# Attention-gated residual, layer normalisation, and top-two routed experts with shared expert

A Trainium2 kernel in raw Bass, and a series of changes to it. Each change is traced through the code, then its result is given.

The kernel first processes 16 row tiles of attention, residual and normalisation, writing normalised rows to `xn_rows` and residual rows to `out`. It then runs 55 jobs: 16 apply the shared expert to whole tiles, and 39 apply routed experts to rows gathered by the pool queue, whose results are added into `out`. Weights pass through the three chunks of `stage` and are split into a high part and a bf16 low part, which the tensor engine multiplies in three groups of matmuls. Each engine has its own program, and most tile buffers rotate over two or four slots. Counting semaphores order the engines, with one DMA semaphore per slot for the rotating loads and stores.

## The inputs

The reference program's inputs, by name, type and shape:

~~~text
x: float32 [4, 512, 512]
ctx_512: float32 [4, 512, 128]
mask_SxS2_bk1: bool [512, 512]
mask_BxS2_bf0: bool [4, 512]
L0_xattn_Wq: float32 [128, 128]
L0_xattn_bq: float32 [128]
L0_xattn_Wk: float32 [128, 128]
L0_xattn_bk: float32 [128]
L0_ffn_router_w: float32 [512, 8]
L0_ffn_gate_up_w: float32 [8, 512, 512]
L0_ffn_down_w: float32 [8, 256, 512]
L0_ffn_shared_gate_w: float32 [512, 256]
L0_ffn_shared_up_w: float32 [512, 256]
L0_ffn_shared_down_w: float32 [256, 512]
~~~

## The kernel

This version passes the check below. Parts that the changes do not touch are left out, as marked.

~~~python
import numpy as np
import concourse.bass as bass
from concourse import mybir
from contextlib import ExitStack
P = 128
B, S, D, H = 4, 512, 512, 128
T = B * S
TILES = T // P
RT = S // P
KC = D // P
E, K, I = 8, 2, 256
IC = I // P
SHARED = 0
LATE = E // 2 + 2
CH = 2
ROUTED = (K * T + E * (P - 1)) // P
JOBS = TILES + ROUTED
EPS = 1e-5
SCALING = float(H) ** -0.5
BIG = 3e38
MASKED = -1e30
LAG = 2
HEAD = RT + LAG
LOOP_END = B - 1
SCRATCH = 2048
SLOTS = 4
def build(nc, x, ctx, mask, kpad, wq, bq, wk, bk, router_w, gate_up_w, down_w, sg_w, su_w, sd_w, out):
    f32r = mybir.dt.float32r
    f32, bf16, i32, u8 = mybir.dt.float32, mybir.dt.bfloat16, mybir.dt.int32, mybir.dt.uint8
    ALU, ACT, X = mybir.AluOpType, mybir.ActivationFunctionType, mybir.AxisListType.X
    x_t = x.rearrange("b (r p) d -> (b r) p d", p=P)
    out_t = out.rearrange("(t p) d -> t p d", p=P)
    xn_dram = nc.dram_tensor("xn_rows", (T, D), f32, kind="Internal").ap()
    xn_t = xn_dram.rearrange("(t p) d -> t p d", p=P)
    stack = ExitStack()
    with stack:
        def sb(name, shape, dt=f32):
            return stack.enter_context(nc.sbuf_tensor(name, shape, dt))
        def sem(name):
            return stack.enter_context(nc.semaphore(name))
        def sems(name, n=SLOTS):
            return [sem(f"{name}{i}") for i in range(n)]
        LN = E + 1 - LATE
        under = ExitStack()
        def u(name, shape, dt=f32):
            return under.enter_context(nc.sbuf_tensor(name, shape, dt))
# ... lines 47 to 113 left out
        NG = ROUTED + 1
        spare = [0]
        def old(name_, shape):
            n = int(np.prod(shape[1:]))
            at, spare[0] = spare[0], spare[0] + n
            letters = "abc"[:len(shape) - 1]
            return pens[:].rearrange("p r s -> p (r s)").bitcast(f32)[:, at:at + n].rearrange(
                f"p ({' '.join(letters)}) -> p {' '.join(letters)}", **dict(zip(letters[1:], shape[2:])))
        G = old("G", [P, K * TILES, NG])
# ... lines 123 to 145 left out
        OB = qkT[:].rearrange("p (c j) -> p c j", j=P)
        R = stage[:].rearrange("p s c d -> p (s c d)")[:, 0:K * TILES * 2 * ROUTED].rearrange(
# ... lines 148 to 153 left out
        bank = [stack.enter_context(nc.psum_tensor(f"bank{i}", [P, 512], f32)) for i in range(8)]
# ... lines 155 to 165 left out
        ld_ctx, ld_small, ld_mask, ld_rw = sem("ld_ctx"), sem("ld_small"), sem("ld_mask"), sem("ld_rw")
        ld_x, st_x2, st_xn = sems("ld_x"), sems("st_x2"), sems("st_xn")
        ld_xg, ld_x2, st_y = sems("ld_xg"), sems("ld_x2"), sems("st_y")
        gt_xg, add_y = sems("gt_xg"), sems("add_y")
        st_trash = sem("st_trash")
        ld_st = sems("ld_st", 3)
        hi_s, lo_s = sem("hi_s"), sem("lo_s")
        c_pool = sem("c_pool")
        c_zero = sem("c_zero")
# ... lines 175 to 183 left out
        xnT_ps, xnT_ready, logit_ps = sem("xnT_ps"), sem("xnT_ready"), sem("logit_ps")
        jxT_ps, xhi_s, xbf_s, xlo_s, g_ps, silu_s, h_s, hT_ps, hhi_s, hbf_s, hlo_s, y_ps, y_s = (
            sem("jxT_ps"), sem("xhi_s"), sem("xbf_s"), sem("xlo_s"), sem("g_ps"), sem("silu_s"), sem("h_s"),
            sem("hT_ps"), sem("hhi_s"), sem("hbf_s"), sem("hlo_s"), sem("y_ps"), sem("y_s"))
        lg_s, top_s, pexp_s, oh_s, rank_ps, rank_s, map_ps, map_s, table_s = (
            sem("lg_s"), sem("top_s"), sem("pexp_s"), sem("oh_s"), sem("rank_ps"), sem("rank_s"),
            sem("map_ps"), sem("map_s"), sem("table_s"))
        consts_s, prob_s, G_s, R_s, OB_s = sem("consts_s"), sem("prob_s"), sem("G_s"), sem("R_s"), sem("OB_s")
        rsum_s, rsraw_s = sem("rsum_s"), sem("rsraw_s")
# ... lines 193 to 196 left out
        def shift(q, r, by):
            return q + (r + by) // SLOTS, (r + by) % SLOTS
        def before(engine, value):
            if not isinstance(value, int):
                value = engine.snap(engine.to_reg(value))
                engine.wait_ge(c_pool, 1)
            return value
        def num(q, r):
            return SLOTS * q + r
        J0 = TILES // SLOTS
        def early(q):
            return isinstance(q, int) and q < 0
        def third(pair, place, i):
            return pair[0][:, place, CH * i:CH * (i + 1), :] if i < 2 else pair[1][:, place]
        gu_src = gate_up_w.rearrange("e (k p) f -> e p k f", p=P)
        dn_src = down_w.rearrange("e (k p) d -> e p k d", p=P)
        def chunk_number(expert, i):
            return 3 * (expert + 1) + i
        def stage_weights(engine, expert, i):
            c = chunk_number(expert, i)
            engine.wait_ge(hi_s, c - 2)
            engine.wait_ge(lo_s, c - 2)
            src = gu_src[expert, :, CH * i:CH * (i + 1), :] if i < 2 else dn_src[expert]
            for a in range(CH):
                engine.dma_start(stage[:, i, a, :], src[:, a, :]).then_inc(ld_st[i], 16)
        @block.sync
        def _(sp):
            sp.dma_start(wqk[:, 0, :], wq).then_inc(ld_small, 16)
            sp.dma_start(wqk[:, 1, :], wk).then_inc(ld_small, 16)
            sp.dma_start(bqk[:, 0:1], bq.rearrange("(p o) -> p o", o=1)).then_inc(ld_small, 16)
            sp.dma_start(bqk[:, 1:2], bk.rearrange("(p o) -> p o", o=1)).then_inc(ld_small, 16)
            sp.dma_start(ctx_in[:], ctx.rearrange("b (r p) h -> p (b r) h", p=P)).then_inc(ld_ctx, 16)
            for r in range(SLOTS):
                sp.dma_start(xin[:, r, :], x_t[r]).then_inc(ld_x[r], 16)
            sp.dma_start(rw[:], router_w.rearrange("(k p) e -> p k e", p=P)).then_inc(ld_rw, 16)
            for i in range(2):
                for half, w in enumerate((sg_w, su_w)):
                    sp.dma_start(stage[:, i, :, half * I:(half + 1) * I],
                                 w.rearrange("(k p) f -> p k f", p=P)[:, CH * i:CH * (i + 1), :]).then_inc(ld_st[i], 16)
            sp.dma_start(stage[:, 2, 0, :], sd_w.rearrange("(k p) d -> p k d", p=P)[:, 0, :]).then_inc(ld_st[2], 16)
            sp.dma_start(stage[:, 2, 1, :], sd_w.rearrange("(k p) d -> p k d", p=P)[:, 1, :]).then_inc(ld_st[2], 16)
            def weights(expert, i):
                stage_weights(sp, expert, i)
            def attention_io(q, r, last=False):
                t = num(q, r)
                sp.wait_ge(x2_s, t + 1)
                sp.dma_start(out_t[t], x2[:, r, :]).then_inc(st_x2[r], 16)
                if not last:
                    sp.dma_start(xin[:, r, :], x_t[t + SLOTS]).then_inc(ld_x[r], 16)
                sp.wait_ge(xn_s, t + 1)
                sp.dma_start(xn_t[t], xn[:, r, :]).then_inc(st_xn[r], 16)
            for i in range(3):
                weights(0, i)
            with sp.Fori(0, B - 1) as b:
                for r in range(RT):
                    attention_io(b, r)
                    if r < 3:
                        weights(b + 1, r)
            for r in range(RT):
                attention_io(B - 1, r, last=True)
                if r < 3:
                    weights(B, r)
            def shared_load(q, r):
                n = num(q, r)
                if isinstance(q, int) and q == 0:
                    sp.wait_ge(st_x2[r], 16 * B)
                else:
                    sp.wait_ge(y_s, n - SLOTS + 1)
                    sp.wait_ge(jxT_ps, n - SLOTS + 1)
                sp.wait_ge(st_xn[r], 16 * B)
                sp.dma_start(xg[:, r, :], xn_t[n]).then_inc(ld_xg[r], 16)
                sp.dma_start(x2[:, r, :], out_t[n]).then_inc(ld_x2[r], 16)
            def shared_store(q, r):
                n = num(q, r)
                sp.wait_ge(y_s, n + 1)
                sp.dma_start(out_t[n], y[:, r, :]).then_inc(st_y[r], 16)
            for r in range(SLOTS):
                shared_load(0, r)
            with sp.Fori(0, J0 - 1) as q:
                for r in range(SLOTS):
                    shared_store(q, r)
                    shared_load(q + 1, r)
            for r in range(SLOTS):
                shared_store(J0 - 1, r)
        @block.gpsimd
        def _(pool):
            steps = [0]
            def then(ins):
                steps[0] += 1
                ins.then_inc(pool_step, 1)
                pool.wait_ge(pool_step, steps[0])
            g = nc.gpsimd
            then(g.memset(ident[:], 0.0))
            then(g.affine_select(out=ident[:], in_=ident[:], compare_op=ALU.not_equal, fill=1.0, base=0,
                                 pattern=[[-1, P]], channel_multiplier=1))
            g.memset(ones[:], 1.0)
# ... lines 293 to 295 left out
            g.dma_start(out_t[TILES], zeros).then_inc(st_trash, 16)
            pool.wait_ge(ld_mask, 32)
            g.tensor_scalar(mask_pen, mask_in[:], MASKED, None, ALU.mult).then_inc(pen_ready0, 1)
            g.tensor_scalar(kpad_pen, kpad_in[:], MASKED, None, ALU.mult).then_inc(pen_ready0, 1)
            pool.wait_ge(pen_ready0, 2)
            def penalty(q, r):
                if not (isinstance(q, int) and q == 0):
                    pool.wait_ge(max_s, before(pool, num(q, r) - SLOTS + 1))
                g.tensor_tensor(pen[:, r, :], mask_pen[:, r, :], kpad_pen[:, q, :], ALU.add).then_inc(pen_s, 1)
            def inv_std(q, r, stat_s, mv, ve, ve_s, rstd, rstd_s):
                t = num(q, r)
                pool.wait_ge(stat_s, before(pool, t + 1))
                g.tensor_scalar(ve[:, r:r + 1], mv[:, r, 1:2], EPS, None, ALU.add).then_inc(ve_s, 1)
                pool.wait_ge(ve_s, before(pool, t + 1))
                g.tensor_tensor(rstd[:, r:r + 1], ve[:, r:r + 1], mhalf[:], ALU.pow).then_inc(rstd_s, 1)
            def low_part(place, i, c):
                pool.wait_ge(hi_s, before(pool, c + 1))
                g.tensor_tensor(third((gu_lo, dn_lo), place, i), stage[:, i],
                                third((gu_hi, dn_hi), place, i).bitcast(f32), ALU.subtract).then_inc(lo_s, 1)
            def step(q, r, first=False, last=False):
                if not last:
                    nq, nr = shift(q, r, 1)
                    inv_std(nq, nr, xstat, mv1, ve1, ve1_s, rstd1, rstd1_s)
                    penalty(nq, nr)
                if not first:
                    pq, pr = shift(q, r, -1)
                    inv_std(pq, pr, mv2_s, mv2, ve2, ve2_s, rstd2, rstd2_s)
                if r < 3:
                    low_part(q + 1, r, chunk_number(q, r))
            inv_std(0, 0, xstat, mv1, ve1, ve1_s, rstd1, rstd1_s)
            penalty(0, 0)
            for i in range(3):
                low_part(SHARED, i, i)
            step(0, 0, first=True)
            for r in range(1, RT):
                step(0, r)
            with pool.Fori(1, B - 1) as b:
                for r in range(RT):
                    step(b, r)
# ... lines 335 to 337 left out
            def iota(dst, pattern, base_, mult):
                return g.iota(dst, pattern=pattern, base=base_, channel_multiplier=mult,
                              allow_small_or_imprecise_dtypes=True)
            pool.wait_ge(max_s, TILES)
            g.memset(jprob[:, 0:TILES], 1.0)
            g.memset(jexpert[:, 0:TILES], SHARED)
            iota(idx8, [[0, TILES], [-1, E]], E, 0).then_inc(first_table, 1)
            iota(k128, [[0, E], [P, TILES]], 0, 0)
            iota(a128[:], [[P, NG]], 1, 0)
            iota(tok1[:], [[0, K], [P, TILES]], 1, 1)
            iota(iota1[:], [[1, P]], 1, 0)
            iota(pidx[:], [[0, 1]], T + 1, 1)
            then(g.memset(triangle[:], 1.0))
            g.affine_select(out=triangle[:], in_=triangle[:], compare_op=ALU.is_gt, fill=0.0, base=0,
                            pattern=[[1, P]], channel_multiplier=-1).then_inc(consts_s, 1)
            for i in range(3):
                low_part(B + 1, i, chunk_number(B, i))
            pool.wait_ge(G_s, 1)
            pool.wait_ge(prob_s, 1)
            pool.wait_ge(lo_s, chunk_number(B, 2) + 1)
            then(g.tensor_tensor(R[:, :, 0], G[:, :, 0:ROUTED], G[:, :, 1:NG], ALU.subtract))
            then(g.tensor_tensor(R[:, :, 1], R[:, :, 0],
                                 prob[:].rearrange("p k t -> p (k t)").unsqueeze(2).to_broadcast([P, K * TILES, ROUTED]),
                                 ALU.mult))
            g.tensor_tensor(R[:, :, 0], R[:, :, 0],
                            tok1[:].rearrange("p k t -> p (k t)").unsqueeze(2).to_broadcast([P, K * TILES, ROUTED]),
                            ALU.mult).then_inc(R_s, 1)
            pool.wait_ge(table_s, 1)
            def gather(q, r):
                n = num(q, r)
                pool.wait_ge(jxT_ps, before(pool, n - SLOTS + 1))
                g.tensor_copy(gidx[:, r, :], jgather[:, bass.ds(n - TILES, 1)]).then_inc(gidx_s, 1)
                pool.wait_ge(gidx_s, before(pool, n - TILES + 1))
                g.indirect_dma_start(
                    out=xg[:, r, :], out_offset=None, in_=xn_dram,
                    in_offset=bass.IndirectOffsetOnAxis(ap=gidx[:, r, :], axis=0),
                    bounds_check=T - 1).then_inc(gt_xg[r], 16)
            def scatter(q, r, after_scatter=True):
                n = num(q, r)
                g.tensor_copy(sidx[:, r, :], jscatter[:, bass.ds(n - TILES, 1)]).then_inc(sidx_s, 1)
                pool.wait_ge(sidx_s, before(pool, n - TILES + 1))
                pool.wait_ge(y_s, before(pool, n + 1))
                if after_scatter:
                    pq, pr = shift(q, r, -1)
                    pool.wait_ge(add_y[pr], before(pool, 16 * (pq - J0 + 1)))
                g.indirect_dma_start(
                    out=out, out_offset=bass.IndirectOffsetOnAxis(ap=sidx[:, r, :], axis=0),
                    in_=y[:, r, :], in_offset=None, bounds_check=T + P - 1, compute_op=ALU.add).then_inc(add_y[r], 16)
            for r in range(SLOTS):
                gather(J0, r)
            for r in range(SLOTS):
                pool.wait_ge(st_y[r], 16 * J0)
            pool.wait_ge(st_trash, 16)
            QL = ROUTED // SLOTS
            for r in range(SLOTS):
                scatter(J0, r, after_scatter=(r > 0))
                gather(J0 + 1, r)
            with pool.Fori(J0 + 1, J0 + QL - 1) as q:
                for r in range(SLOTS):
                    scatter(q, r)
                    gather(q + 1, r)
            for r in range(SLOTS):
                scatter(J0 + QL - 1, r)
                if r < ROUTED % SLOTS:
                    gather(J0 + QL, r)
            for r in range(ROUTED % SLOTS):
                scatter(J0 + QL, r)
            for r in range(SLOTS):
                pool.wait_ge(add_y[r], 16 * (QL + (1 if r < ROUTED % SLOTS else 0)))
        @block.scalar
        def _(act):
# ... lines 409 to 417 left out
            for b in range(B):
                act.wait_ge(ctxT_ps, b + 1)
                a.copy(ctxT[:, b % 2, :], ps_ctxT[:]).then_inc(ctxT_ready, 1)
                for w, dst in enumerate((qT, kT)):
                    act.wait_ge(proj_ps, 2 * b + w + 1)
                    a.activation(dst[:, b * S:(b + 1) * S], ps_proj[w][:], ACT.Identity, bias=bqk[:, w:w + 1],
                                 scale=SCALING if w == 0 else 1.0).then_inc(proj_ready, 1)
            def q_copy(q, r):
                t = num(q, r)
                if not (isinstance(q, int) and q == 0):
                    act.wait_ge(score_ps, t - SLOTS + 1)
                a.copy(q_tile[:, r, :], qT[:, bass.ds(P * t, P)]).then_inc(q_ready, 1)
            def expo(q, r):
                t = num(q, r)
                act.wait_ge(nbias_s, t + 1)
                a.activation(sc[:, r, :], sc[:, r, :], ACT.Exp, bias=nbias[:, r:r + 1], scale=rstd1[:, r:r + 1],
                             accum_out=rowsum[:, r:r + 1]).then_inc(exp_s, 1)
            def xnT_copy(q, r):
                t = num(q, r)
                act.wait_ge(xnT_ps, t + 1)
                a.copy(xT[:, r % 2].rearrange("p k t -> p (k t)"), ps_xnT[r % 2][:]).then_inc(xnT_ready, 1)
            def high_part(place, i, c, visit):
                act.wait_ge(ld_st[i], 32 * (visit + 1))
                a.copy(third((gu_hi, dn_hi), place, i), stage[:, i]).then_inc(hi_s, 1)
            def step(q, r, drop_q=False):
                expo(q, r)
                tq, tr = shift(q, r, -2)
                if not early(tq):
                    xnT_copy(tq, tr)
                if not drop_q:
                    q_copy(*shift(q, r, 2))
                if r < 3:
                    high_part(q + 1, r, chunk_number(q, r), q + 1)
            act.wait_ge(proj_ready, 2 * B)
            act.wait_ge(st_trash, 16)
            q_copy(0, 0)
            q_copy(0, 1)
            for i in range(3):
                high_part(SHARED, i, i, 0)
            for t in range(HEAD):
                step(t // RT, t % RT)
            with act.Fori(1, LOOP_END) as b:
                for d in range(RT):
                    step(*shift(b, LAG, d))
# ... lines 462 to 467 left out
            def x_high(q, r):
                n = num(q, r)
                act.wait_ge(jxT_ps, n + 1)
                if not (isinstance(q, int) and n < 2):
                    act.wait_ge(g_ps, n - 1)
                bank_ = ps_xT[r % 2][:].rearrange("p (k t) -> p k t", k=KC)
                a.copy(x_hi[:, r % 2], bank_).then_inc(xhi_s, 1)
                a.copy(x_bf[:, r % 2], bank_).then_inc(xbf_s, 1)
            def h_high(q, r):
                n = num(q, r)
                act.wait_ge(hT_ps, n + 1)
                if not (isinstance(q, int) and n < 2):
                    act.wait_ge(y_ps, n - 1)
                bank_ = ps_hT[:, 0:I].rearrange("p (c t) -> p c t", c=IC)
                a.copy(h_hi[:, r % 2], bank_).then_inc(hhi_s, 1)
                a.copy(h_bf[:, r % 2], bank_).then_inc(hbf_s, 1)
            def silu(q, r):
                n = num(q, r)
                act.wait_ge(g_ps, n + 1)
                if not (isinstance(q, int) and n < 2):
                    act.wait_ge(hT_ps, n - 1)
                a.activation(h[:, r % 2, :], ps_g[r % 2][:, 0:I], ACT.Silu,
                             scale=jprob[:, bass.ds(n, 1)]).then_inc(silu_s, 1)
            def job_step(q, r, last=False):
                pq, pr = shift(q, r, -1)
                if not early(pq):
                    h_high(pq, pr)
                silu(q, r)
                if not last:
                    x_high(*shift(q, r, 1))
            act.wait_ge(first_table, 1)
            for r in range(SLOTS):
                act.wait_ge(st_xn[r], 16 * B)
            act.wait_ge(logit_ps, TILES)
            x_high(0, 0)
            act.wait_ge(top_s, 1)
            a.activation(pexp[:], top[:], ACT.Exp, scale=-1.0).then_inc(pexp_s, 1)
            for n in range(2):
                job_step(0, n)
                high_part(B + 1, n, chunk_number(B, n), B + 1)
            high_part(B + 1, 2, chunk_number(B, 2), B + 1)
            act.wait_ge(rank_ps, 1)
            a.copy(rank.rearrange("p a t e -> p (a t e)"), ps_rank[:, 0:2 * TILES * E]).then_inc(rank_s, 1)
            for n in range(2, 10):
                job_step(n // SLOTS, n % SLOTS)
            act.wait_ge(map_ps, 1)
            a.copy(amap[:].rearrange("p a j -> p (a j)"), ps_map[:, 0:2 * ROUTED]).then_inc(map_s, 1)
            for i in range(3):
                stage_weights(act, B + 1, i)
            for n in range(10, TILES):
                if n == TILES - 1:
                    act.wait_ge(table_s, 1)
                job_step(n // SLOTS, n % SLOTS)
                for c in range(2 * (n - 10), min(2 * (n - 10) + 2, 3 * LN)):
                    e, i = B + 1 + c // 3, c % 3
                    high_part(e + 1, i, chunk_number(e, i), e + 1)
                for c in range(2 * (n - 10) + 3, min(2 * (n - 10) + 5, 3 * LN)):
                    stage_weights(act, B + 1 + c // 3, c % 3)
            QF = JOBS // SLOTS
            with act.Fori(J0, QF) as q:
                for r in range(SLOTS):
                    job_step(q, r)
            for r in range(JOBS % SLOTS):
                job_step(QF, r, last=(r == JOBS % SLOTS - 1))
            h_high(QF, JOBS % SLOTS - 1)
        @block.vector
        def _(dve):
            v = nc.vector
            def x_stats(q, r):
                dve.wait_ge(ld_x[r], 16 * (q + 1))
                v.bn_stats(bn1[:, r, :], xin[:, r, :]).then_inc(bn1_s, 1)
            def x2_stats(q, r):
                dve.wait_ge(x2_s, num(q, r) + 1)
                v.bn_stats(bn2[:, r, :], x2[:, r, :]).then_inc(bn2_s, 1)
            def aggregate(q, r, bn, bn_s, mv, mv_s):
                dve.wait_ge(bn_s, before(dve, num(q, r) + 1))
                v.bn_aggr(mv[:, r, :], bn[:, r, :]).then_inc(mv_s, 1)
            def raw_scores(q, r):
                t = num(q, r)
                dve.wait_ge(score_ps, t + 1)
                dve.wait_ge(xstat, t + 1)
                v.scalar_tensor_tensor(sc[:, r, :], xin[:, r, :], mv1[:, r, 0:1], ps_score[r % 2][:],
                                       ALU.subtract, ALU.mult).then_inc(raw_s, 1)
            def mask_and_max(q, r):
                t = num(q, r)
                dve.wait_ge(raw_s, before(dve, t + 1))
                dve.wait_ge(pen_s, before(dve, t + 1))
                v.tensor_tensor_reduce(out=sc[:, r, :], in0=sc[:, r, :], in1=pen[:, r, :], scale=1.0, scalar=-BIG,
                                       op0=ALU.add, op1=ALU.max, accum_out=rowmax[:, r:r + 1]).then_inc(max_s, 1)
            def neg_max(q, r):
                t = num(q, r)
                dve.wait_ge(max_s, t + 1)
                dve.wait_ge(rstd1_s, t + 1)
                v.scalar_tensor_tensor(nbias[:, r:r + 1], rowmax[:, r:r + 1], -1.0, rstd1[:, r:r + 1],
                                       ALU.mult, ALU.mult).then_inc(nbias_s, 1)
            def kept_sum(q, r):
                dve.wait_ge(exp_s, num(q, r) + 1)
                v.scalar_tensor_tensor(rowsum[:, r:r + 1], rowmax[:, r:r + 1], MASKED / 2, rowsum[:, r:r + 1],
                                       ALU.is_gt, ALU.mult).then_inc(rsum_s, 1)
            def inv_sum(q, r):
                dve.wait_ge(rsum_s, num(q, r) + 1)
                v.reciprocal(rinv[:, r:r + 1], rowsum[:, r:r + 1]).then_inc(rinv_s, 1)
            def residual(q, r):
                dve.wait_ge(rinv_s, num(q, r) + 1)
                if not (isinstance(q, int) and q == 0):
                    dve.wait_ge(st_x2[r], 16 * q)
                v.scalar_tensor_tensor(x2[:, r, :], sc[:, r, :], rinv[:, r:r + 1], xin[:, r, :],
                                       ALU.mult, ALU.add).then_inc(x2_s, 1)
            def normal(q, r):
                t = num(q, r)
                dve.wait_ge(rstd2_s, t + 1)
                if not (isinstance(q, int) and q == 0):
                    dve.wait_ge(st_xn[r], 16 * q)
                    dve.wait_ge(xnT_ps, t - SLOTS + 1)
                v.tensor_scalar(xn[:, r, :], x2[:, r, :], mv2[:, r, 0:1], rstd2[:, r:r + 1],
                                ALU.subtract, ALU.mult).then_inc(xn_s, 1)
# ... lines 584 to 607 left out
            for t in range(HEAD):
                step(t // RT, t % RT)
            with dve.Fori(1, LOOP_END) as b:
                for d in range(RT):
                    step(*shift(b, LAG, d))
# ... lines 613 to 622 left out
            def then(ins):
                steps[0] += 1
                ins.then_inc(dve_step, 1)
                dve.wait_ge(dve_step, steps[0])
            def wide(column, shape):
                return column.unsqueeze(2).to_broadcast(shape)
            def choose():
                dve.wait_ge(first_table, 1)
                dve.wait_ge(lg_s, 1)
                src = lg[:]
                for k in range(K):
                    then(v.tensor_reduce(top[:, k], src, X, ALU.max))
                    then(v.tensor_tensor(eq, src, wide(top[:, k], [P, TILES, E]), ALU.is_equal))
                    then(v.tensor_tensor(eq, eq, idx8, ALU.mult))
                    then(v.tensor_reduce(best[:], eq, X, ALU.max))
                    then(v.tensor_tensor(oh[:, k], idx8, wide(best[:], [P, TILES, E]), ALU.is_equal))
                    if k == 0:
                        then(v.scalar_tensor_tensor(lg2, oh[:, 0], -BIG, lg[:], ALU.mult, ALU.add))
                        src = lg2
                v.tensor_scalar(top[:], top[:], -88.0, BIG, ALU.max, ALU.min).then_inc(top_s, 1)
                v.tensor_tensor(ohs[:], oh[:, 0], oh[:, 1], ALU.add).then_inc(oh_s, 1)
            def count():
# ... lines 645 to 671 left out
            def job_of_choice():
                then(v.tensor_tensor(G, wide(slots, [P, K * TILES, NG]),
                                     a128[:].unsqueeze(1).to_broadcast([P, K * TILES, NG]), ALU.is_ge))
                v.tensor_reduce(acol[:], G[:, :, 1:NG], X, ALU.add).then_inc(G_s, 1)
                dve.wait_ge(G_s, 1)
                then(v.scalar_tensor_tensor(bcol[:], acol[:], -float(P), slots, ALU.mult, ALU.add))
            def row_of_choice(half):
                c0, c1 = half * TILES, (half + 1) * TILES
                v.tensor_tensor(OB[:, c0:c1], iota1[:].unsqueeze(1).to_broadcast([P, TILES, P]),
                                wide(bcol[:, c0:c1], [P, TILES, P]), ALU.is_equal).then_inc(OB_s, 1)
            def job_experts():
                then(v.tensor_scalar(ntile[:, 0], ntile[:, 3], float(P), 1.0, ALU.mult, ALU.add))
                then(v.tensor_tensor(ecmp[:], wide(a128[:, 0:ROUTED], [P, ROUTED, E]),
                                     ntile[:, 0].unsqueeze(1).to_broadcast([P, ROUTED, E]), ALU.is_ge))
                then(v.tensor_reduce(efl[:], ecmp[:], X, ALU.add))
                v.tensor_scalar(jexpert[:, TILES:JOBS], efl[:], float(E - 1), 1.0, ALU.min, ALU.add)
            def tables():
                dve.wait_ge(map_s, 1)
                then(v.tensor_scalar(hole[:], amap[:, 0], 0.0, None, ALU.is_equal))
                v.tensor_scalar(jgather[:], amap[:, 0], -1.0, 0.0, ALU.add, ALU.max)
                then(v.scalar_tensor_tensor(jf[:], hole[:], pidx[:], amap[:, 0], ALU.mult, ALU.add))
                v.tensor_copy(jprob[:, TILES:JOBS], amap[:, 1])
                v.tensor_scalar(jscatter[:], jf[:], -1.0, None, ALU.add).then_inc(table_s, 1)
            def h_low(q, r):
                n = num(q, r)
                dve.wait_ge(hbf_s, n + 1)
                if not (isinstance(q, int) and n < 2):
                    dve.wait_ge(y_ps, n - 1)
                v.tensor_tensor(h_lo[:, r % 2], ps_hT[:, 0:I].rearrange("p (c t) -> p c t", c=IC),
                                h_hi[:, r % 2].bitcast(f32), ALU.subtract).then_inc(hlo_s, 1)
            def x_low(q, r):
                n = num(q, r)
                dve.wait_ge(xbf_s, n + 1)
                if not (isinstance(q, int) and n < 2):
                    dve.wait_ge(g_ps, n - 1)
                v.tensor_tensor(x_lo[:, r % 2], ps_xT[r % 2][:].rearrange("p (k t) -> p k t", k=KC),
                                x_hi[:, r % 2].bitcast(f32), ALU.subtract).then_inc(xlo_s, 1)
            def low_part(expert, i):
                dve.wait_ge(hi_s, chunk_number(expert, i) + 1)
                v.tensor_tensor(third((gu_lo, dn_lo), expert + 1, i), stage[:, i],
                                third((gu_hi, dn_hi), expert + 1, i).bitcast(f32), ALU.subtract).then_inc(lo_s, 1)
            def gated(q, r):
                n = num(q, r)
                if isinstance(q, int) and n == TILES:
                    dve.wait_ge(table_s, 1)
                dve.wait_ge(silu_s, n + 1)
                v.scalar_tensor_tensor(h[:, r % 2, :], ps_g[r % 2][:, I:2 * I], jprob[:, bass.ds(n, 1)],
                                       h[:, r % 2, :], ALU.mult, ALU.mult).then_inc(h_s, 1)
            def y_out(q, r, shared):
                n = num(q, r)
                dve.wait_ge(y_ps, n + 1)
                if isinstance(q, int) and 0 < q <= J0:
                    dve.wait_ge(st_y[r], 16 * q)
                elif not isinstance(q, int) or q > J0:
                    dve.wait_ge(add_y[r], 16 * (q - J0))
                if shared:
                    dve.wait_ge(ld_x2[r], 16 * (q + 1))
                    v.tensor_tensor(y[:, r, :], ps_y[r % 2][:], x2[:, r, :], ALU.add).then_inc(y_s, 1)
                else:
                    v.tensor_copy(y[:, r, :], ps_y[r % 2][:]).then_inc(y_s, 1)
            def job_step(q, r, shared=False, last=False):
                pq, pr = shift(q, r, -1)
                if not early(pq):
                    h_low(pq, pr)
                gated(q, r)
                if not last:
                    x_low(*shift(q, r, 1))
                if not early(pq):
                    y_out(pq, pr, shared)
# ... lines 741 to 750 left out
            job_of_choice()
            job_step(1, 1, shared=True)
            row_of_choice(0)
            job_step(1, 2, shared=True)
            row_of_choice(1)
            job_step(1, 3, shared=True)
            job_experts()
            for n in range(8, 11):
                job_step(n // SLOTS, n % SLOTS, shared=True)
            tables()
            for n in range(11, TILES + 1):
                c0 = 2 * (n - 11)
                for c in range(c0, min(c0 + 2, 3 * LN)):
                    low_part(B + 1 + c // 3, c % 3)
                job_step(n // SLOTS, n % SLOTS, shared=True)
            QF = JOBS // SLOTS
            for r in range(1, SLOTS):
                job_step(J0, r)
            with dve.Fori(J0 + 1, QF) as q:
                for r in range(SLOTS):
                    job_step(q, r)
            for r in range(JOBS % SLOTS):
                job_step(QF, r, last=(r == JOBS % SLOTS - 1))
            lq, lr = QF, JOBS % SLOTS - 1
            h_low(lq, lr)
            y_out(lq, lr, False)
        @block.tensor
        def _(pe):
# ... lines 779 to 800 left out
            def scores(q, r):
                t = num(q, r)
                pe.wait_ge(q_ready, t + 1)
                if not (isinstance(q, int) and num(q, r) < 2):
                    pe.wait_ge(raw_s, t - 1)
                tn.matmul(ps_score[r % 2][:], q_tile[:, r, :], kT[:, bass.ds(S * q, S)], start=True,
                          stop=True).then_inc(score_ps, 1)
            def xn_transpose(q, r):
                t = num(q, r)
                pe.wait_ge(xn_s, t + 1)
                if not (isinstance(q, int) and num(q, r) < 2):
                    pe.wait_ge(xnT_ready, t - 1)
                for k in range(KC):
                    last = tn.transpose(ps_xnT[r % 2][:, k * P:(k + 1) * P], xn[:, r, k * P:(k + 1) * P], ident[:])
                last.then_inc(xnT_ps, 1)
            def logits(q, r):
                t = num(q, r)
                pe.wait_ge(xnT_ready, t + 1)
                for k in range(KC):
                    last = tn.matmul(ps_logit[:, bass.ds(E * t, E)], xT[:, r % 2, k, :], rw[:, k, :],
                                     start=(k == 0), stop=(k == KC - 1))
                last.then_inc(logit_ps, 1)
            def step(q, r, last=False):
                if not last:
                    scores(*shift(q, r, 1))
                pq, pr = shift(q, r, -2)
                if not early(pq):
                    xn_transpose(pq, pr)
                    logits(pq, pr)
            scores(0, 0)
            for t in range(HEAD):
                step(t // RT, t % RT)
            with pe.Fori(1, LOOP_END) as b:
                for d in range(RT):
                    step(*shift(b, LAG, d))
# ... lines 836 to 840 left out
            def x_transpose(q, r):
                n = num(q, r)
                if isinstance(q, int) and q < J0:
                    pe.wait_ge(ld_xg[r], 16 * (q + 1))
                else:
                    pe.wait_ge(gt_xg[r], 16 * (q - J0 + 1))
                if not (isinstance(q, int) and num(q, r) < 2):
                    pe.wait_ge(xlo_s, n - 1)
                for k in range(KC):
                    last = tn.transpose(ps_xT[r % 2][:, k * P:(k + 1) * P], xg[:, r, k * P:(k + 1) * P], ident[:])
                last.then_inc(jxT_ps, 1)
            def expert(n):
                return pe.value_load(jexpert[0:1, bass.ds(n, 1)], min_val=0, max_val=E)
            def gate_up(q, r):
                n = num(q, r)
                e = expert(n)
                pe.wait_ge(xhi_s, n + 1)
                if not (isinstance(q, int) and num(q, r) < 2):
                    pe.wait_ge(h_s, n - 1)
                for k in range(KC):
                    tn.matmul(ps_g[r % 2][:], x_hi[:, r % 2, k, :], gu_hi[:, e, k, :], start=(k == 0), stop=False)
                pe.wait_ge(xbf_s, n + 1)
                for k in range(KC):
                    tn.matmul(ps_g[r % 2][:], x_bf[:, r % 2, k, :], gu_lo[:, e, k, :], start=False, stop=False)
                pe.wait_ge(xlo_s, n + 1)
                for k in range(KC):
                    last = tn.matmul(ps_g[r % 2][:], x_lo[:, r % 2, k, :], gu_hi[:, e, k, :], start=False,
                                     stop=(k == KC - 1))
                last.then_inc(g_ps, 1)
            def h_transpose(q, r):
                n = num(q, r)
                pe.wait_ge(h_s, n + 1)
                if not (isinstance(q, int) and num(q, r) == 0):
                    pe.wait_ge(hlo_s, n)
                    pe.wait_ge(hbf_s, n)
                for c in range(IC):
                    last = tn.transpose(ps_hT[:, c * P:(c + 1) * P], h[:, r % 2, c * P:(c + 1) * P], ident[:])
                last.then_inc(hT_ps, 1)
            def down(q, r):
                n = num(q, r)
                e = expert(n)
                pe.wait_ge(hhi_s, n + 1)
                if not (isinstance(q, int) and num(q, r) < 2):
                    pe.wait_ge(y_s, n - 1)
                for c in range(IC):
                    tn.matmul(ps_y[r % 2][:], h_hi[:, r % 2, c, :], dn_hi[:, e, c, :], start=(c == 0), stop=False)
                pe.wait_ge(hbf_s, n + 1)
                for c in range(IC):
                    tn.matmul(ps_y[r % 2][:], h_bf[:, r % 2, c, :], dn_lo[:, e, c, :], start=False, stop=False)
                pe.wait_ge(hlo_s, n + 1)
                for c in range(IC):
                    last = tn.matmul(ps_y[r % 2][:], h_lo[:, r % 2, c, :], dn_hi[:, e, c, :], start=False,
                                     stop=(c == IC - 1))
                last.then_inc(y_ps, 1)
            def job_step(q, r, last=False):
                pq, pr = shift(q, r, -1)
                if not early(pq):
                    h_transpose(pq, pr)
                gate_up(q, r)
                if not last:
                    x_transpose(*shift(q, r, 1))
                if not early(pq):
                    down(pq, pr)
            pe.wait_ge(first_table, 1)
            pe.wait_ge(raw_s, TILES)
            x_transpose(0, 0)
            pe.wait_ge(lo_s, 3)
            job_step(0, 0)
            job_step(0, 1)
            pe.wait_ge(consts_s, 1)
            pe.wait_ge(oh_s, 1)
# ... lines 912 to 918 left out
            for i in range(K * TILES):
                last = tn.matmul(ps_map[:, 0:2 * ROUTED], OB[:, i, :], R[:, i].rearrange("p a j -> p (a j)"),
                                 start=(i == 0), stop=(i == K * TILES - 1))
            last.then_inc(map_ps, 1)
            for n in range(10, TILES):
                if n == TILES - 1:
                    pe.wait_ge(table_s, 1)
                job_step(n // SLOTS, n % SLOTS)
            pe.wait_ge(lo_s, 3 * (E + 1))
            QF = JOBS // SLOTS
            with pe.Fori(TILES // SLOTS, QF) as q:
                for r in range(SLOTS):
                    job_step(q, r)
# ... lines 932 to 935 left out
_INS = ['x', 'ctx_512', 'mask_SxS2_bk1', 'mask_BxS2_bf0', 'L0_xattn_Wq', 'L0_xattn_bq', 'L0_xattn_Wk',
        'L0_xattn_bk', 'L0_ffn_router_w', 'L0_ffn_gate_up_w', 'L0_ffn_down_w', 'L0_ffn_shared_gate_w',
        'L0_ffn_shared_up_w', 'L0_ffn_shared_down_w']
def kernel(**inputs):
    import concourse.bacc as _bacc
    from concourse.bass_utils import run_bass_kernel_spmd as _run
    nc = _bacc.Bacc("TRN2", target_bir_lowering=False, num_devices=1, dynamic_dma_scratch_size=SCRATCH)
    arrays, args = {}, []
    for name in _INS:
        a = np.ascontiguousarray(inputs[name])
        arrays[f"in_{name}"] = a
        args.append(nc.dram_tensor(f"in_{name}", a.shape, mybir.dt.from_np(a.dtype), kind="ExternalInput").ap())
    args.append(nc.dram_tensor("out_rows", (T + P, D), mybir.dt.float32, kind="ExternalOutput").ap())
# ... lines 949 to 952 left out
~~~

## The check

Each version is built for the chip and then run in the instruction-level simulator with its race detector on. The run must end, and the outputs must be finite and agree with the reference within bounds. A version can fail by a data race (a PSUM bank conflict among them), a semaphore race, a deadlock, NaN or inf, wrong values, a read of memory that it has not written, or a refusal by the build. The simulator fills memory that was never written with NaN and refuses most reads of bytes that still belong to an earlier tile.

## Change 1, to the kernel above

~~~diff
--- before.py
+++ after.py
@@ -212,13 +212,6 @@
         dn_src = down_w.rearrange("e (k p) d -> e p k d", p=P)
         def chunk_number(expert, i):
             return 3 * (expert + 1) + i
-        def stage_weights(engine, expert, i):
-            c = chunk_number(expert, i)
-            engine.wait_ge(hi_s, c - 2)
-            engine.wait_ge(lo_s, c - 2)
-            src = gu_src[expert, :, CH * i:CH * (i + 1), :] if i < 2 else dn_src[expert]
-            for a in range(CH):
-                engine.dma_start(stage[:, i, a, :], src[:, a, :]).then_inc(ld_st[i], 16)
         @block.sync
         def _(sp):
             sp.dma_start(wqk[:, 0, :], wq).then_inc(ld_small, 16)
@@ -236,7 +229,12 @@
             sp.dma_start(stage[:, 2, 0, :], sd_w.rearrange("(k p) d -> p k d", p=P)[:, 0, :]).then_inc(ld_st[2], 16)
             sp.dma_start(stage[:, 2, 1, :], sd_w.rearrange("(k p) d -> p k d", p=P)[:, 1, :]).then_inc(ld_st[2], 16)
             def weights(expert, i):
-                stage_weights(sp, expert, i)
+                c = chunk_number(expert, i)
+                sp.wait_ge(hi_s, c - 2)
+                sp.wait_ge(lo_s, c - 2)
+                src = gu_src[expert, :, CH * i:CH * (i + 1), :] if i < 2 else dn_src[expert]
+                for a in range(CH):
+                    sp.dma_start(stage[:, i, a, :], src[:, a, :]).then_inc(ld_st[i], 16)
             def attention_io(q, r, last=False):
                 t = num(q, r)
                 sp.wait_ge(x2_s, t + 1)
@@ -272,12 +270,16 @@
                 sp.dma_start(out_t[n], y[:, r, :]).then_inc(st_y[r], 16)
             for r in range(SLOTS):
                 shared_load(0, r)
-            with sp.Fori(0, J0 - 1) as q:
+            for q in range(J0 - 1):
                 for r in range(SLOTS):
                     shared_store(q, r)
                     shared_load(q + 1, r)
-            for r in range(SLOTS):
-                shared_store(J0 - 1, r)
+            sp.wait_ge(map_ps, 1)
+            for e in range(B + 1, E):
+                for i in range(3):
+                    weights(e, i)
+                shared_store(J0 - 1, e - B - 1)
+            shared_store(J0 - 1, SLOTS - 1)
         @block.gpsimd
         def _(pool):
             steps = [0]
@@ -350,11 +352,8 @@
             then(g.memset(triangle[:], 1.0))
             g.affine_select(out=triangle[:], in_=triangle[:], compare_op=ALU.is_gt, fill=0.0, base=0,
                             pattern=[[1, P]], channel_multiplier=-1).then_inc(consts_s, 1)
-            for i in range(3):
-                low_part(B + 1, i, chunk_number(B, i))
             pool.wait_ge(G_s, 1)
             pool.wait_ge(prob_s, 1)
-            pool.wait_ge(lo_s, chunk_number(B, 2) + 1)
             then(g.tensor_tensor(R[:, :, 0], G[:, :, 0:ROUTED], G[:, :, 1:NG], ALU.subtract))
             then(g.tensor_tensor(R[:, :, 1], R[:, :, 0],
                                  prob[:].rearrange("p k t -> p (k t)").unsqueeze(2).to_broadcast([P, K * TILES, ROUTED]),
@@ -504,25 +503,19 @@
             a.activation(pexp[:], top[:], ACT.Exp, scale=-1.0).then_inc(pexp_s, 1)
             for n in range(2):
                 job_step(0, n)
-                high_part(B + 1, n, chunk_number(B, n), B + 1)
-            high_part(B + 1, 2, chunk_number(B, 2), B + 1)
             act.wait_ge(rank_ps, 1)
             a.copy(rank.rearrange("p a t e -> p (a t e)"), ps_rank[:, 0:2 * TILES * E]).then_inc(rank_s, 1)
             for n in range(2, 10):
                 job_step(n // SLOTS, n % SLOTS)
             act.wait_ge(map_ps, 1)
             a.copy(amap[:].rearrange("p a j -> p (a j)"), ps_map[:, 0:2 * ROUTED]).then_inc(map_s, 1)
-            for i in range(3):
-                stage_weights(act, B + 1, i)
             for n in range(10, TILES):
                 if n == TILES - 1:
                     act.wait_ge(table_s, 1)
                 job_step(n // SLOTS, n % SLOTS)
-                for c in range(2 * (n - 10), min(2 * (n - 10) + 2, 3 * LN)):
-                    e, i = B + 1 + c // 3, c % 3
+                for c in (2 * (n - 10), 2 * (n - 10) + 1):
+                    e, i = B + c // 3, c % 3
                     high_part(e + 1, i, chunk_number(e, i), e + 1)
-                for c in range(2 * (n - 10) + 3, min(2 * (n - 10) + 5, 3 * LN)):
-                    stage_weights(act, B + 1 + c // 3, c % 3)
             QF = JOBS // SLOTS
             with act.Fori(J0, QF) as q:
                 for r in range(SLOTS):
@@ -694,7 +687,7 @@
                 v.tensor_scalar(jscatter[:], jf[:], -1.0, None, ALU.add).then_inc(table_s, 1)
             def h_low(q, r):
                 n = num(q, r)
-                dve.wait_ge(hbf_s, n + 1)
+                dve.wait_ge(hhi_s, n + 1)
                 if not (isinstance(q, int) and n < 2):
                     dve.wait_ge(y_ps, n - 1)
                 v.tensor_tensor(h_lo[:, r % 2], ps_hT[:, 0:I].rearrange("p (c t) -> p c t", c=IC),
@@ -760,8 +753,8 @@
             tables()
             for n in range(11, TILES + 1):
                 c0 = 2 * (n - 11)
-                for c in range(c0, min(c0 + 2, 3 * LN)):
-                    low_part(B + 1 + c // 3, c % 3)
+                for c in (c0, c0 + 1):
+                    low_part(B + c // 3, c % 3)
                 job_step(n // SLOTS, n % SLOTS, shared=True)
             QF = JOBS // SLOTS
             for r in range(1, SLOTS):
~~~

This change moves the late experts' weight loads from `act` to the sync queue after `map_ps`, defers expert `B`'s high and low parts to the later job steps, drops the pool's `lo_s` wait, and makes `h_low` wait on `hhi_s`. Two things are to be checked: whether expert `B`'s chunks in `stage` are read before `R` overwrites them, and whether `h_low` has `ps_hT`'s bank free of other engines.

`R` views the first `K * TILES * 2 * ROUTED` = 2 * 16 * 2 * 39 = 2496 of the 3072 fp32 in each partition of `stage`, so it covers chunks 0 and 1 and part of 2. Expert `B`'s weights are loaded there by `weights(B, r)`. `act` now reads them only after `act.wait_ge(map_ps, 1)`, and the matmuls behind `map_ps` read `R`, so the weights under `R` are already overwritten. That fault comes second: the pool writes `R` behind `G_s`, raised in `job_of_choice()`. The vector steps printed after that call begin at `job_step(1, 1, shared=True)`, job 5, so job 0's `h_low` precedes it.

`h_high` copies `ps_hT[:, 0:I]` twice, first into `h_hi` with `hhi_s`, then into `h_bf` with `hbf_s`. For job 0, `hhi_s` reaches 1 when the first copy ends, and the second copy then reads the same 256 columns on 128 partitions. `dve.wait_ge(hhi_s, n + 1)` passes at 1, and the `y_ps` wait is skipped for `n < 2`. Nothing orders `h_low`'s read of `ps_hT` behind the `h_bf` copy. The Trainium skill's PSUM page counts two engines reading one bank and quadrant together as a collision.

Verdict: it fails with a data race.

Result: the version failed with a data race.

~~~text
PsumBankConflict: PSUM bank conflict (core 0): DVE READ(bank3) and the earlier Activation READ(bank3) both use PSUM bank 3, partitions 0-31, and nothing orders them: the earlier instruction is Activation instruction #88 and engine DVE is only synchronized with Activation instructions through #87. Two engines may not access one 2048-byte PSUM bank within the same 32-partition quadrant at the same time, reads included and whether or not their bytes overlap (here partitions 0-127 on Activation and 0-127 on DVE): the bank is one single-ported RAM per partition and the hardware does not arbitrate. On trn2 the NEFF runs to completion and NRT reports TRAINIUM_NC_ERROR_TYPE_PSUM_COLLISION (NRT_EXEC_COMPLETED_WITH_ERR, code 1004), a colliding read can return corrupted data and a colliding Activation or DVE write is mostly dropped; measured for every pairing of a PE write, an Activation read or write and a DVE read or write in one block, clean across quadrants and across banks. Order the two with a semaphore wait, or put them on different banks. (neuron-cc's scheduler fences such pairs, in a pass concourse does not run; Tile serializes the accesses to each PSUM bank.)
[cut]
~~~

## Change 2, to the kernel above

~~~diff
--- before.py
+++ after.py
@@ -236,7 +236,12 @@
             sp.dma_start(stage[:, 2, 0, :], sd_w.rearrange("(k p) d -> p k d", p=P)[:, 0, :]).then_inc(ld_st[2], 16)
             sp.dma_start(stage[:, 2, 1, :], sd_w.rearrange("(k p) d -> p k d", p=P)[:, 1, :]).then_inc(ld_st[2], 16)
             def weights(expert, i):
-                stage_weights(sp, expert, i)
+                c = chunk_number(expert, i)
+                sp.wait_ge(hi_s, c - 2)
+                sp.wait_ge(lo_s, c - 2)
+                src = gu_src[expert, :, CH * i:CH * (i + 1), :] if i < 2 else dn_src[expert]
+                for a in range(CH):
+                    sp.dma_start(stage[:, i, a, :], src[:, a, :]).then_inc(ld_st[i], 16)
             def attention_io(q, r, last=False):
                 t = num(q, r)
                 sp.wait_ge(x2_s, t + 1)
@@ -272,7 +277,7 @@
                 sp.dma_start(out_t[n], y[:, r, :]).then_inc(st_y[r], 16)
             for r in range(SLOTS):
                 shared_load(0, r)
-            with sp.Fori(0, J0 - 1) as q:
+            for q in range(J0 - 1):
                 for r in range(SLOTS):
                     shared_store(q, r)
                     shared_load(q + 1, r)
~~~

This change writes the body of `stage_weights` out inside the sync engine's `weights` and replaces the `sp.Fori` over the shared jobs with an unrolled Python loop. Two things are to be checked: whether `weights` still waits on `hi_s` and `lo_s` before overwriting each `stage` chunk, and whether every unrolled `shared_load(q + 1, r)` waits for the last readers of `xg` and `x2`.

`chunk_number(expert, i)` is 3 * (expert + 1) + i, so chunk `c` replaces chunk `c - 3` in the same third of `stage`. The high part of chunk `c - 3` brings `hi_s` to `c - 2`, and its low part brings `lo_s` to `c - 2`. The written-out body has `sp.wait_ge(hi_s, c - 2)` and `sp.wait_ge(lo_s, c - 2)` in front of both `sp.dma_start` calls. For expert 0, chunk 3 waits for 1 and 1. Both readers of the old chunk are therefore finished before each load, and `act` still finds `stage_weights` defined for its own calls.

The Python loop gives `q` = 0, 1, 2, so `shared_load(q + 1, r)` sees 1, 2, 3 and takes the `else` branch. Job `n` reuses the slot of job `n - 4`. The last reader of `xg` there is `x_transpose`, which brings `jxT_ps` to `n - 3`. The last reader of `x2` is `y_out`, which brings `y_s` to `n - 3`. The branch waits for exactly `n - SLOTS + 1` on both, from 1 for job 4 to 12 for job 15.

Verdict: it passes the check.

Result: the version passed the check.

## Change 3, to the kernel above

~~~diff
--- before.py
+++ after.py
@@ -226,7 +226,7 @@
             sp.dma_start(bqk[:, 0:1], bq.rearrange("(p o) -> p o", o=1)).then_inc(ld_small, 16)
             sp.dma_start(bqk[:, 1:2], bk.rearrange("(p o) -> p o", o=1)).then_inc(ld_small, 16)
             sp.dma_start(ctx_in[:], ctx.rearrange("b (r p) h -> p (b r) h", p=P)).then_inc(ld_ctx, 16)
-            for r in range(SLOTS):
+            for r in range(2):
                 sp.dma_start(xin[:, r, :], x_t[r]).then_inc(ld_x[r], 16)
             sp.dma_start(rw[:], router_w.rearrange("(k p) e -> p k e", p=P)).then_inc(ld_rw, 16)
             for i in range(2):
@@ -235,6 +235,8 @@
                                  w.rearrange("(k p) f -> p k f", p=P)[:, CH * i:CH * (i + 1), :]).then_inc(ld_st[i], 16)
             sp.dma_start(stage[:, 2, 0, :], sd_w.rearrange("(k p) d -> p k d", p=P)[:, 0, :]).then_inc(ld_st[2], 16)
             sp.dma_start(stage[:, 2, 1, :], sd_w.rearrange("(k p) d -> p k d", p=P)[:, 1, :]).then_inc(ld_st[2], 16)
+            for r in range(2, SLOTS):
+                sp.dma_start(xin[:, r, :], x_t[r]).then_inc(ld_x[r], 16)
             def weights(expert, i):
                 stage_weights(sp, expert, i)
             def attention_io(q, r, last=False):
~~~

This change issues the first loads of `xin` slots 2 and 3 after the shared expert's weight loads instead of directly after slots 0 and 1. Two things are to be checked: whether every reader of `xin` slots 2 and 3 is ordered behind that slot's own `ld_x`, and whether the sync queue reaches the moved loads without a wait that depends on them.

`ld_x` is a list of four semaphores, and each load of slot `r` raises only `ld_x[r]`, by 16. `x_stats(q, r)` waits for `16 * (q + 1)` on that same semaphore, so tiles 2 and 3 wait for 16 on `ld_x[2]` and `ld_x[3]`. `raw_scores` reads `xin` behind `xstat` for its tile, and `residual` follows it through `raw_s`, `max_s`, `nbias_s`, `exp_s`, `rsum_s` and `rinv_s`. The next load of each slot, in `attention_io`, follows `sp.wait_ge(x2_s, t + 1)`, raised by `residual`. The readers depend on the slot's own count and the refill on `x2_s`, and the order of the first loads among slots alters neither.

Between the old place and the new one stand the `rw` load and six `stage` loads, all plain `sp.dma_start` calls with no wait. The first wait on the queue comes afterwards, in `weights(0, 0)`, for `hi_s` at 3 - 2 = 1. The moved loads write `xin` only, and the six in front write `stage`. The queue therefore issues slots 2 and 3 without needing any engine to progress.

Verdict: it passes the check.

Result: the version passed the check.

## Change 4, to the kernel above

~~~diff
--- before.py
+++ after.py
@@ -851,9 +851,8 @@
                 last.then_inc(jxT_ps, 1)
             def expert(n):
                 return pe.value_load(jexpert[0:1, bass.ds(n, 1)], min_val=0, max_val=E)
-            def gate_up(q, r):
-                n = num(q, r)
-                e = expert(n)
+            def gate_up(q, r, e):
+                n = num(q, r)
                 pe.wait_ge(xhi_s, n + 1)
                 if not (isinstance(q, int) and num(q, r) < 2):
                     pe.wait_ge(h_s, n - 1)
@@ -894,9 +893,10 @@
                 last.then_inc(y_ps, 1)
             def job_step(q, r, last=False):
                 pq, pr = shift(q, r, -1)
+                e = expert(num(q, r))
                 if not early(pq):
                     h_transpose(pq, pr)
-                gate_up(q, r)
+                gate_up(q, r, e)
                 if not last:
                     x_transpose(*shift(q, r, 1))
                 if not early(pq):
~~~

This change loads the expert number at the start of the tensor engine's `job_step`, before `h_transpose`, and passes it to `gate_up` as an argument. Two things are to be checked: whether `jexpert` entry `n` is written and visible to the tensor engine at the earlier load, and whether `e` still holds job `n`'s expert when `gate_up` indexes `gu_hi` and `gu_lo`.

Entries 0 to 15 of `jexpert` come from `g.memset(jexpert[:, 0:TILES], SHARED)`. The pool issues it before the `iota` that raises `first_table`, and each Q7 core finishes its share of the memset before its share of the `iota`. `pe.wait_ge(first_table, 1)` stands before the first `job_step`. Entries 16 to 54 are written by the vector engine in `job_experts()`, ahead of `tables()`, whose last instruction raises `table_s`; the skill's tensor-engine page gives VectorE a strict FIFO. The tensor engine waits for `table_s` at `n == TILES - 1`, before job 15's step, so job 16's earlier load already finds its entry. Moving the load inside one step crosses neither wait.

`expert(num(q, r))` uses the same index as before, and `gate_up` receives the result as `e`. Between that load and the matmuls on `gu_hi[:, e, k, :]` and `gu_lo[:, e, k, :]`, only `h_transpose` is added, which has waits and transposes and no `value_load`. `down` loads the previous job's expert into its own local `e`, and it runs after `gate_up`. Job `n`'s matmuls therefore index job `n`'s expert.

Verdict: it passes the check.

Result: the version passed the check.

## Change 5, to the kernel above

~~~diff
--- before.py
+++ after.py
@@ -272,7 +272,7 @@
                 sp.dma_start(out_t[n], y[:, r, :]).then_inc(st_y[r], 16)
             for r in range(SLOTS):
                 shared_load(0, r)
-            with sp.Fori(0, J0 - 1) as q:
+            for q in range(J0 - 1):
                 for r in range(SLOTS):
                     shared_store(q, r)
                     shared_load(q + 1, r)
~~~

This change replaces the sync engine's `sp.Fori` loop over `shared_store` and `shared_load` with a Python loop that is unrolled when the kernel is built. Two things are to be checked: whether `shared_load` with an integer `q + 1` takes the branch that waits on `y_s` and `jxT_ps`, and whether each `shared_store` waits for its own job's `y_s` count.

`range(J0 - 1)` gives `q` = 0, 1, 2, so `shared_load` receives the integers 1, 2 and 3. Its test is `isinstance(q, int) and q == 0`, which is false for all three, and the `else` branch waits for `n - SLOTS + 1` on `y_s` and `jxT_ps`. Job `n - 4` held the slot: its `x_transpose` read `xg` and brought `jxT_ps` to `n - 3`, and its `y_out` read `x2` and brought `y_s` to `n - 3`. These are the awaited counts, 1 for job 4 up to 12 for job 15, so both buffers are free at each load.

`shared_store(q, r)` sets `n = num(q, r)` = 4q + r and waits for `y_s` at `n + 1`. `y_out` raises `y_s` once per job in job order, so that count covers this job's write of `y[:, r, :]`. The loop stores jobs 0 to 11 and the lines after it store 12 to 15, giving each `st_y[r]` four stores. That is the 64 which the pool awaits as `16 * J0`.

Verdict: it passes the check.

Result: the version passed the check.
